# A change to a kernel

A Trainium2 kernel in raw Bass. Each change is traced through the code before it is run; then its result is given, and at the end why.

## The inputs

From the reference program:

~~~python
kernel_name = 'mk_dlrm_tower_d1_rec_r8_ce2d71'
~~~

The reference program's inputs, by name, type and shape:

~~~text
dense_ctx: float32 [512, 16]
ids: int32 [512, 27]
tbl_0: float32 [1000, 128]
tbl_1: float32 [125000, 128]
tbl_2: float32 [1250, 128]
tbl_3: float32 [1250, 128]
tbl_4: float32 [1250, 128]
tbl_5: float32 [12500, 128]
tbl_6: float32 [1000, 128]
tbl_7: float32 [1000, 128]
tbl_8: float32 [12500, 128]
tbl_9: float32 [12500, 128]
tbl_10: float32 [1000, 128]
tbl_11: float32 [12500, 128]
tbl_12: float32 [12500, 128]
tbl_13: float32 [1000, 128]
tbl_14: float32 [1000, 128]
tbl_15: float32 [12500, 128]
tbl_16: float32 [1250, 128]
tbl_17: float32 [1000, 128]
tbl_18: float32 [1250, 128]
tbl_19: float32 [12500, 128]
tbl_20: float32 [1250, 128]
tbl_21: float32 [12500, 128]
tbl_22: float32 [1250, 128]
tbl_23: float32 [1250, 128]
tbl_24: float32 [1250, 128]
tbl_25: float32 [1250, 128]
tbl_26: float32 [1250, 128]
W_top1: float32 [367, 512]
b_top1: float32 [512]
W_top2: float32 [512, 256]
b_top2: float32 [256]
W_top3: float32 [256, 1]
~~~

## The kernel

This version passes the check below.

~~~python
import concourse.bass as bass
from concourse import mybir
from contextlib import ExitStack
VOCAB = [1000, 125000, 1250, 1250, 1250, 12500, 1000, 1000, 12500, 12500, 1000, 12500, 12500, 1000, 1000,
         12500, 1250, 1000, 1250, 12500, 1250, 12500, 1250, 1250, 1250, 1250, 1250]
NF = len(VOCAB)
P = 128
BATCH = 512
BT = BATCH // P
FP = 32
S = 4
NG = P // S
JQ = 4
NC = (NF + JQ - 1) // JQ
JW = NC * JQ
IN = NF - 1
WIDE = (S - 1) * FP + IN
NI = [min(JQ * (c + 1) - 1, IN) for c in range(NC)]
ROW0 = [sum(NI[:c]) for c in range(NC + 1)]
ZR = ROW0[NC]
DENSE = 16
H1, H2 = 512, 256
M1, M2 = H1 // P, H2 // P
ONEHOT_ROWS = 1000
NO = 7
ONEHOT = [f for f in range(NF) if VOCAB[f] == ONEHOT_ROWS][:NO]
KT = 8
KP = ONEHOT_ROWS // KT
GATHER = [f for f in range(NF) if f not in ONEHOT]
NO0 = 7
ORDER = GATHER + ONEHOT[::-1]
NGA = [NF - NO0, NF - NO]
CH = 4
CHUNKS = [[list(range(a, min(a + CH, NGA[b // 2]))) for a in range(0, NGA[b // 2], CH)] for b in range(BT)]
CHUNK0 = [sum(len(CHUNKS[a]) for a in range(b)) for b in range(BT + 1)]
UNITS = [(0, t) for t in range(NO0)] + [(1, t) for t in range(NO)]
HALF = BATCH // 2
KG = 2
GROUPS = KT // KG
RING = 5
WARM = 13
AHEAD = 2
RAW = 3
SETS = 8
SQ = NG // SETS
EARLY = 1
FILL = {
    0: dict(first=(1, 1), second=(1, 1), layer1=(1, 1), layer2=(0, 1), layer3=(0, 1)),
    1: dict(first=(1, 1), second=(1, 1), layer1=(1, 1), layer2=(0, 1), layer3=(0, 1)),
    2: dict(first=(0, 1), second=(0, 1), layer1=(0, 1), layer2=(0, 1), layer3=(0, 1)),
    3: dict(first=(0, 0), second=(0, 0), layer1=(0, 0), layer2=(0, 0), layer3=(0, 0)),
}
def order():
    units = [("look_up", u, 0) for u in range(len(UNITS))]
    chunks = [[("rows", b, c) for c in range(len(CHUNKS[b]))] for b in range(BT)] + [[]]
    def take(queue, n):
        taken = queue[:n]
        del queue[:n]
        return taken
    out = take(units, 2)
    while len(units) > NO:
        out += take(units, 1) + take(chunks[0], 1)
    for _ in range(EARLY):
        out += take(units, 1) + take(chunks[0], 1)
    out += chunks[0]
    for b in range(BT):
        out += [("dots", b, h) for h in range(SETS)]
        for stage in ("first", "second", "layer1", "layer2", "layer3"):
            n_units, n_chunks = FILL[b][stage]
            out += take(units, n_units) + take(chunks[b + 1], n_chunks)
            out.append((stage, b, 0))
        if b == 1:
            out += units
        out += chunks[b + 1]
    return out
ORDER_OF_STAGES = order()
def compare_ahead(stages):
    units = [x for x in stages if x[0] == "look_up"]
    out = [units[0]]
    for x in stages:
        if x[0] != "look_up":
            out.append(x)
        elif x != units[-1]:
            out.append(units[units.index(x) + 1])
    return out
def tower(nc, tables, gather_ids, onehot_ids, constants, dense_t, w1, b1, w2, b2, w3, y):
    fp32, fp32r, fp16, i32 = mybir.dt.float32, mybir.dt.float32r, mybir.dt.float16, mybir.dt.int32
    ALU = mybir.AluOpType
    ACT = mybir.ActivationFunctionType
    with ExitStack() as ctx:
        def sb(name, shape, dt):
            return ctx.enter_context(nc.sbuf_tensor(name, shape, dt))
        def sem(name):
            return ctx.enter_context(nc.semaphore(name))
        ids_sb = sb("ids_sb", [P, BT, NF], i32)
        consts = sb("consts", [P, P + 1], fp32)
        ident, minus_row0 = consts[:, 0:P], consts[:, P:P + 1]
        warm = sb("warm", [P, BATCH], mybir.dt.bfloat16)
        w1_sb = sb("w1_sb", [P, JQ, H1], fp32)
        b1_sb = sb("b1_sb", [P, M1], fp32)
        w2_sb = sb("w2_sb", [P, M1, H2], fp32)
        b2_sb = sb("b2_sb", [P, M2], fp32)
        w3_sb = sb("w3_sb", [P, M2], fp32)
        rows = sb("rows", [P, 2, NGA[0], P], fp32)
        rowsT = sb("rowsT", [P, BATCH, FP], fp32)
        raw = sb("raw", [KP, RAW, KT * P], fp32)
        top = sb("top", [KP, NO, KT * P], fp32r)
        low = sb("low", [KP, NO, KT * P], fp32r)
        raw_ids = sb("raw_ids", [P, RAW, BATCH], i32)
        ids_wide = sb("ids_wide", [KP, NO, BATCH], fp16)
        hot = sb("hot", [KP, RING, KG, HALF], fp32r)
        dots = sb("dots", [WIDE, JW, NG], fp32)
        dotsQ = sb("dotsQ", [P, S, ZR], fp32)
        dotsT = sb("dotsT", [P, JQ, BATCH], fp32)
        h1 = sb("h1", [P, M1, P], fp32)
        h2 = sb("h2", [P, M2, P], fp32)
        y_sb = sb("y_sb", [1, BATCH], fp32)
        ps = ctx.enter_context(nc.psum_tensor("ps", [P, 8, 512], fp32))
        TR = [0, 1]
        DOT = [4, 5]
        Q0, Q1 = 6, 7
        FIRST = [(Q0, (0, 1, 2)), (Q1, (3, 4)), (DOT[0], (5,)), (DOT[1], (6,))]
        HID = [DOT[0], DOT[1], Q0, Q1]
        def acc(u):
            return ps[:, Q1 if u < NO0 and u % 2 else 2, 0:HALF]
        ids_in = sem("ids_in")
        consts_in = sem("consts_in")
        raw_ids_in = [sem(f"raw_ids_in{t}") for t in range(NO)]
        mlp_in = sem("mlp_in")
        raw_in = [sem(f"raw_in{t}") for t in range(NO)]
        rows_in = [[sem(f"rows_in{b}_{c}") for c in range(len(CHUNKS[b]))] for b in range(BT)]
        warm_ready = sem("warm_ready")
        pads_zero = sem("pads_zero")
        ids_stored = sem("ids_stored")
        top_ready = sem("top_ready")
        low_ready = sem("low_ready")
        hot_ready = sem("hot_ready")
        hot_used = sem("hot_used")
        acc_stored = sem("acc_stored")
        tr_ready = sem("tr_ready")
        tr_stored = sem("tr_stored")
        dots_ready = sem("dots_ready")
        dots_dve_stored = sem("dots_dve_stored")
        dots_act_stored = sem("dots_act_stored")
        q_ready = sem("q_ready")
        q_dve_stored = sem("q_dve_stored")
        q_act_stored = sem("q_act_stored")
        z_ready = sem("z_ready")
        z_dve_stored = sem("z_dve_stored")
        z_act_stored = sem("z_act_stored")
        h1_ready = sem("h1_ready")
        h1_dve_stored = sem("h1_dve_stored")
        h1_act_stored = sem("h1_act_stored")
        h2_ready = sem("h2_ready")
        h2_dve_stored = sem("h2_dve_stored")
        h2_act_stored = sem("h2_act_stored")
        y_ready = sem("y_ready")
        y_stored = sem("y_stored")
        y_out = sem("y_out")
        block = ctx.enter_context(nc.Block())
        @block.sync
        def _(sp):
            def load_ids(t):
                sp.dma_start(raw_ids[:, t % RAW, :], onehot_ids[t:t + 1, :].broadcast_to([P, BATCH])).then_inc(raw_ids_in[t], 16)
            def load_table(t):
                src = tables[ONEHOT[t]].rearrange("(p k) d -> p (k d)", k=KT)
                for a, b in ((0, 120), (120, KP)):
                    sp.dma_start(raw[a:b, t % RAW, :], src[a:b, :]).then_inc(raw_in[t], 16)
            sp.dma_start(ids_sb[:], gather_ids).then_inc(ids_in, 16)
            load_table(0)
            for t in range(1, NO):
                if t >= RAW:
                    sp.wait_ge(ids_stored, t - RAW + 1)
                load_ids(t)
                if t >= RAW:
                    sp.wait_ge(low_ready, t - RAW + 1)
                load_table(t)
            sp.wait_ge(acc_stored, NO0)
            for q in range(JQ):
                sp.dma_start(w1_sb[:, q, :], w1[:, q, :]).then_inc(mlp_in, 16)
            for dst, src in ((b1_sb[:], b1), (w2_sb[:], w2), (b2_sb[:], b2), (w3_sb[:], w3),
                             (dotsT[ZR:ZR + DENSE, 0, :], dense_t)):
                sp.dma_start(dst, src).then_inc(mlp_in, 16)
            sp.wait_ge(y_stored, BT)
            sp.dma_start(y, y_sb[:]).then_inc(y_out, 16)
            sp.wait_ge(y_out, 16)
        @block.gpsimd
        def _(pool):
            pool.wait_ge(ids_in, 16)
            for b in range(BT):
                for c, chunk in enumerate(CHUNKS[b]):
                    if b >= 2:
                        pool.wait_ge(tr_ready, CHUNK0[b - 2] + c + 1)
                    for n in chunk:
                        f = ORDER[n]
                        nc.gpsimd.indirect_dma_start(
                            out=rows[:, b % 2, n, :], out_offset=None, in_=tables[f],
                            in_offset=bass.IndirectOffsetOnAxis(ap=ids_sb[:, b, f:f + 1], axis=0),
                        ).then_inc(rows_in[b][c], 16)
        @block.tensor
        def _(pe):
            def keep_warm(n):
                for _ in range(n):
                    nc.tensor.matmul(ps[:, DOT[0], :], warm[:, 0:P], warm[:], start=True, stop=True)
            def look_up(u):
                half, t = UNITS[u]
                if half == 0 or t >= NO0:
                    pe.wait_ge(top_ready, t + 1)
                    pe.wait_ge(low_ready, t + 1)
                if u >= 2:
                    pe.wait_ge(acc_stored, u - 1 if u < NO0 else u)
                for k in range(KT):
                    i, n = divmod(u * KT + k, KG)
                    if n == 0:
                        pe.wait_ge(hot_ready, i + 1)
                    hot_k = hot[:, i % RING, n, :]
                    nc.tensor.matmul(acc(u), top[:, t, k * P:(k + 1) * P], hot_k, start=(k == 0), stop=False)
                    last = nc.tensor.matmul(acc(u), low[:, t, k * P:(k + 1) * P], hot_k, start=False,
                                            stop=(k == KT - 1))
                    if n == KG - 1:
                        last.then_inc(hot_used, 1)
            def transpose_rows(b, c):
                i = CHUNK0[b] + c
                if i == 0:
                    pe.wait_ge(consts_in, 16)
                pe.wait_ge(rows_in[b][c], 16 * len(CHUNKS[b][c]))
                if i >= 2:
                    pe.wait_ge(tr_stored, i - 1)
                for n, f in enumerate(CHUNKS[b][c]):
                    last = nc.tensor.transpose(ps[:, TR[i % 2], n * P:(n + 1) * P], rows[:, b % 2, f, :], ident)
                last.then_inc(tr_ready, 1)
            def multiply_rows(b, h):
                i = b * SETS + h
                if h == 0:
                    pe.wait_ge(pads_zero, b // 2 + 1)
                    pe.wait_ge(tr_stored, CHUNK0[b + 1])
                    pe.wait_ge(acc_stored, len(UNITS) if b >= 2 else NO0)
                if i >= 2:
                    pe.wait_ge(dots_dve_stored, i - 1)
                    pe.wait_ge(dots_act_stored, i - 1)
                for g in range(SQ):
                    at = b * P + (h * SQ + g) * S
                    four = rowsT[:, at:at + S, :]
                    out = ps[0:WIDE, DOT[i % 2], g * S * JW:(g + 1) * S * JW].rearrange("p (s j) -> p s j", s=S)
                    last = nc.tensor.matmul(out, four.rearrange("p s f -> p (s f)")[:, 0:WIDE], four[:, :, 0:JW],
                                            start=True, stop=True)
                last.then_inc(dots_ready, 1)
            def first_transposes(b):
                pe.wait_ge(dots_dve_stored, (b + 1) * SETS)
                pe.wait_ge(dots_act_stored, (b + 1) * SETS)
                if b:
                    pe.wait_ge(y_stored, b)
                for bank, sets in FIRST:
                    for n, c in enumerate(sets):
                        last = nc.tensor.transpose(ps[:, bank, n * P:n * P + WIDE],
                                                   dots[:, c * JQ:(c + 1) * JQ, :].rearrange("p q g -> p (q g)"),
                                                   ident[0:WIDE, 0:WIDE])
                    last.then_inc(q_ready, 1)
            def second_transposes(b):
                pe.wait_ge(q_dve_stored, b + 1)
                pe.wait_ge(q_act_stored, b + 1)
                for bank, pair in ((Q0, (0, 1)), (Q1, (2, 3))):
                    for n, s in enumerate(pair):
                        last = nc.tensor.transpose(ps[0:ZR, bank, n * P:(n + 1) * P], dotsQ[:, s, :], ident)
                    last.then_inc(z_ready, 1)
            def layer1(b):
                if b == 0:
                    pe.wait_ge(mlp_in, (JQ + 5) * 16)
                for m in range(M1):
                    for q in range(JQ):
                        if m == 0:
                            pe.wait_ge(z_dve_stored, JQ * b + q + 1)
                            pe.wait_ge(z_act_stored, JQ * b + q + 1)
                        k = ZR + DENSE if q == 0 else ZR
                        last = nc.tensor.matmul(ps[:, HID[m], 0:P], w1_sb[0:k, q, m * P:(m + 1) * P],
                                                dotsT[0:k, q, b * P:(b + 1) * P], start=(q == 0), stop=(q == JQ - 1))
                    last.then_inc(h1_ready, 1)
            def layer2(b):
                seen = 0
                for m, k in ((0, 0), (0, 1), (0, 2), (1, 0), (0, 3), (1, 1), (1, 2), (1, 3)):
                    if k == seen:
                        pe.wait_ge((h1_dve_stored, h1_act_stored)[k % 2], 2 * b + k // 2 + 1)
                        seen += 1
                    last = nc.tensor.matmul(ps[:, HID[m], 0:P], w2_sb[:, k, m * P:(m + 1) * P],
                                            h1[:, k, :], start=(k == 0), stop=(k == M1 - 1))
                    if k == M1 - 1:
                        last.then_inc(h2_ready, 1)
            def layer3(b):
                for k in range(M2):
                    pe.wait_ge((h2_dve_stored, h2_act_stored)[k], b + 1)
                    last = nc.tensor.matmul(ps[0:1, Q0, 0:P], w3_sb[:, k:k + 1], h2[:, k, :],
                                            start=(k == 0), stop=(k == M2 - 1))
                last.then_inc(y_ready, 1)
            pe.wait_ge(warm_ready, 1)
            keep_warm(WARM)
            for stage, b, n in ORDER_OF_STAGES:
                if stage == "look_up":
                    look_up(b)
                elif stage == "rows":
                    transpose_rows(b, n)
                elif stage == "dots":
                    multiply_rows(b, n)
                elif stage == "first":
                    first_transposes(b)
                elif stage == "second":
                    second_transposes(b)
                elif stage == "layer1":
                    layer1(b)
                elif stage == "layer2":
                    layer2(b)
                else:
                    layer3(b)
        def store_dots(copy, b, h, lanes):
            for s in lanes:
                part = slice(s * FP, min((s + 1) * FP, WIDE))
                src = ps[part, DOT[(b * SETS + h) % 2], 0:SQ * S * JW].rearrange(
                    "p (g s j) -> p j g s", g=SQ, s=S)[:, :, :, s]
                last = copy(dots[part, :, h * SQ:(h + 1) * SQ], src)
            return last
        def store_first(wait, copy, b, places):
            for place in places:
                bank, sets = FIRST[place]
                wait(q_ready, len(FIRST) * b + place + 1)
                for n, c in enumerate(sets):
                    src = ps[:, bank, n * P:(n + 1) * P].rearrange("p (s i) -> p s i", s=S)
                    last = copy(dotsQ[:, :, ROW0[c]:ROW0[c + 1]], src[:, :, 0:NI[c]])
            return last
        def store_second(copy, b, pair, q):
            src = ps[0:ZR, (Q0, Q1)[pair], 0:2 * P].rearrange("p (s q g) -> p q s g", s=2, q=JQ)
            dst = dotsT[0:ZR, :, b * P + pair * 2 * NG:b * P + (pair + 1) * 2 * NG]
            return copy(dst.rearrange("p q (s g) -> p q s g", s=2)[:, q], src[:, q])
        @block.scalar
        def _(act):
            def take_top(t):
                act.wait_ge(raw_in[t], 32)
                nc.scalar.copy(top[:, t, :], raw[:, t % RAW, :]).then_inc(top_ready, 1)
            def store_ids(t):
                act.wait_ge(raw_ids_in[t], 16)
                nc.scalar.activation(ids_wide[:, t, :], raw_ids[0:KP, t % RAW, :], ACT.Identity,
                                     bias=minus_row0[0:KP]).then_inc(ids_stored, 1)
            def look_up(u):
                half, t = UNITS[u]
                if u + AHEAD < NO:
                    store_ids(u + AHEAD)
                    take_top(u + AHEAD)
                act.wait_ge(hot_used, (u + 1) * GROUPS)
                nc.scalar.copy(rowsT[:, half * HALF:(half + 1) * HALF, NF - 1 - t], acc(u)).then_inc(acc_stored, 1)
            def store_rows(b, c):
                i = CHUNK0[b] + c
                act.wait_ge(tr_ready, i + 1)
                n, w = CHUNKS[b][c][0], len(CHUNKS[b][c])
                src = ps[:, TR[i % 2], 0:w * P].rearrange("p (f s) -> p s f", f=w)
                nc.scalar.copy(rowsT[:, b * P:(b + 1) * P, n:n + w], src).then_inc(tr_stored, 1)
            act.dma_start(raw_ids[:, 0, :], onehot_ids[0:1, :].broadcast_to([P, BATCH])).then_inc(raw_ids_in[0], 16)
            act.dma_start(consts[:], constants).then_inc(consts_in, 16)
            act.wait_ge(consts_in, 16)
            for t in range(AHEAD):
                store_ids(t)
                take_top(t)
            for stage, b, n in ORDER_OF_STAGES:
                if stage == "look_up":
                    look_up(b)
                elif stage == "rows":
                    store_rows(b, n)
                elif stage == "dots":
                    act.wait_ge(dots_ready, b * SETS + n + 1)
                    store_dots(nc.scalar.copy, b, n, (2, 3)).then_inc(dots_act_stored, 1)
                elif stage == "first":
                    store_first(act.wait_ge, nc.scalar.copy, b, (1, 3)).then_inc(q_act_stored, 1)
                elif stage == "second":
                    act.wait_ge(z_ready, 2 * b + 2)
                    for q in range(JQ):
                        store_second(nc.scalar.copy, b, 1, q).then_inc(z_act_stored, 1)
                elif stage == "layer1":
                    for m in (1, 3):
                        act.wait_ge(h1_ready, M1 * b + m + 1)
                        nc.scalar.activation(h1[:, m, :], ps[:, HID[m], 0:P],
                                             ACT.Relu, bias=b1_sb[:, m:m + 1]).then_inc(h1_act_stored, 1)
                elif stage == "layer2":
                    act.wait_ge(h2_ready, M2 * b + 2)
                    nc.scalar.activation(h2[:, 1, :], ps[:, HID[1], 0:P],
                                         ACT.Relu, bias=b2_sb[:, 1:2]).then_inc(h2_act_stored, 1)
        @block.vector
        def _(dve):
            def take_low(t):
                dve.wait_ge(top_ready, t + 1)
                nc.vector.tensor_tensor(low[:, t, :], raw[:, t % RAW, :], top[:, t, :],
                                        ALU.subtract).then_inc(low_ready, 1)
            def look_up(u):
                if 0 < u < NO:
                    take_low(u)
                if u < NO:
                    dve.wait_ge(ids_stored, u + 1)
                half, t = UNITS[u]
                ids = ids_wide[:, t, half * HALF:(half + 1) * HALF]
                for k in range(KT):
                    i, n = divmod(u * KT + k, KG)
                    if n == 0 and i >= RING:
                        dve.wait_ge(hot_used, i - RING + 1)
                    last = nc.vector.tensor_scalar(hot[:, i % RING, n, :], ids, float(k), None,
                                                   ALU.is_equal)
                    if n == KG - 1:
                        last.then_inc(hot_ready, 1)
                if u == 0:
                    take_low(0)
            def zero_pads(half):
                nc.vector.memset(rowsT[:, half * HALF:(half + 1) * HALF, NF:FP], 0.0).then_inc(pads_zero, 1)
            nc.vector.memset(warm[:], 0.0).then_inc(warm_ready, 1)
            zero_pads(0)
            for stage, b, n in compare_ahead(ORDER_OF_STAGES):
                if stage == "look_up":
                    look_up(b)
                elif stage == "dots":
                    dve.wait_ge(dots_ready, b * SETS + n + 1)
                    store_dots(nc.vector.tensor_copy, b, n, (0, 1)).then_inc(dots_dve_stored, 1)
                elif stage == "first":
                    store_first(dve.wait_ge, nc.vector.tensor_copy, b, (0, 2)).then_inc(q_dve_stored, 1)
                elif stage == "second":
                    dve.wait_ge(z_ready, 2 * b + 1)
                    for q in range(JQ):
                        store_second(nc.vector.tensor_copy, b, 0, q).then_inc(z_dve_stored, 1)
                elif stage == "layer1":
                    for m in (0, 2):
                        dve.wait_ge(h1_ready, M1 * b + m + 1)
                        nc.vector.tensor_scalar(h1[:, m, :], ps[:, HID[m], 0:P], b1_sb[:, m:m + 1], 0.0,
                                                ALU.add, ALU.max).then_inc(h1_dve_stored, 1)
                elif stage == "layer2":
                    dve.wait_ge(h2_ready, M2 * b + 1)
                    nc.vector.tensor_scalar(h2[:, 0, :], ps[:, HID[0], 0:P],
                                            b2_sb[:, 0:1], 0.0, ALU.add, ALU.max).then_inc(h2_dve_stored, 1)
                elif stage == "layer3":
                    if b == 0:
                        zero_pads(1)
                    dve.wait_ge(y_ready, b + 1)
                    nc.vector.tensor_copy(y_sb[:, b * P:(b + 1) * P], ps[0:1, Q0, 0:P]).then_inc(y_stored, 1)
def kernel(**inputs):
    import numpy as np
    import concourse.bacc as bacc
    from concourse.bass_utils import run_bass_kernel_spmd
    ids = np.asarray(inputs["ids"]).reshape(BT, S, NG, NF).transpose(2, 1, 0, 3).reshape(P, BT, NF)
    onehot_ids = ids[:, :, ONEHOT].transpose(2, 1, 0).reshape(NO, BATCH)
    w_top1 = np.asarray(inputs["W_top1"])
    w1 = np.zeros((P, JQ, H1), w_top1.dtype)
    for j in range(1, NF):
        for i in range(j):
            a, c = sorted((ORDER[i], ORDER[j]))
            w1[ROW0[j // JQ] + i, j % JQ] = w_top1[a * NF - a * (a + 1) // 2 + c - a - 1]
    w1[ZR:ZR + DENSE, 0] = w_top1[NF * (NF - 1) // 2:]
    args = {
        "gather_ids": ids,
        "onehot_ids": onehot_ids,
        "constants": np.concatenate([np.eye(P), -KT * np.arange(P)[:, None]], 1).astype(np.float32),
        "dense_t": np.asarray(inputs["dense_ctx"]).T,
        "w1": w1,
        "b1": np.asarray(inputs["b_top1"]).reshape(M1, P).T,
        "w2": np.asarray(inputs["W_top2"]).reshape(M1, P, H2).transpose(1, 0, 2),
        "b2": np.asarray(inputs["b_top2"]).reshape(M2, P).T,
        "w3": np.asarray(inputs["W_top3"]).reshape(M2, P).T,
    }
    nc = bacc.Bacc("TRN2", target_bir_lowering=False, num_devices=1)
    arrays = {}
    def dram(name, a):
        arrays[name] = np.ascontiguousarray(a)
        return nc.dram_tensor(name, arrays[name].shape, mybir.dt.from_np(arrays[name].dtype), kind="ExternalInput").ap()
    tables = [dram(f"tbl_{f}", inputs[f"tbl_{f}"]) for f in range(NF)]
    args = {name: dram(name, a) for name, a in args.items()}
    y = nc.dram_tensor("y", (1, BATCH), mybir.dt.float32, kind="ExternalOutput").ap()
    tower(nc, tables, y=y, **args)
    r = run_bass_kernel_spmd(nc, [arrays], core_ids=[0])
    return r.results[0]["y"].reshape(BATCH, 1)
~~~

## The check

Each version is built for the chip and then run in the instruction-level simulator with its race detector on. The run must end, and the outputs must be finite and agree with the reference within bounds. A version can fail by a data race, a semaphore race, a deadlock, NaN or inf, wrong values, a read of memory that it has not written, or a refusal by the build. The simulator fills memory that was never written with NaN and refuses most reads of bytes that still belong to an earlier tile.

## Change 1, to the kernel above

~~~diff
--- before.py
+++ after.py
@@ -10,45 +10,50 @@
 FP = 32
 S = 4
 NG = P // S
-JQ = 4
-NC = (NF + JQ - 1) // JQ
-JW = NC * JQ
+JQ = 3
+NC = NF // JQ
 IN = NF - 1
 WIDE = (S - 1) * FP + IN
 NI = [min(JQ * (c + 1) - 1, IN) for c in range(NC)]
 ROW0 = [sum(NI[:c]) for c in range(NC + 1)]
 ZR = ROW0[NC]
 DENSE = 16
+DENSE_PRODUCTS = ((0, 0), (0, 1), (1, 0), (1, 1), (0, 2), (2, 0))
 H1, H2 = 512, 256
 M1, M2 = H1 // P, H2 // P
-ONEHOT_ROWS = 1000
-NO = 7
-ONEHOT = [f for f in range(NF) if VOCAB[f] == ONEHOT_ROWS][:NO]
-KT = 8
-KP = ONEHOT_ROWS // KT
+KP = 125
+SMALL = [f for f in range(NF) if VOCAB[f] == 1000]
+LARGER = [f for f in range(NF) if VOCAB[f] == 1250][:1]
+ONEHOT = SMALL + LARGER
+KT = [VOCAB[f] // KP for f in ONEHOT]
+NO, NO0 = len(ONEHOT), len(SMALL)
+TILE0 = [sum(KT[:t]) if t < NO0 else 2 * KT[0] * (t - NO0) for t in range(NO)]
 GATHER = [f for f in range(NF) if f not in ONEHOT]
-NO0 = 7
 ORDER = GATHER + ONEHOT[::-1]
 NGA = [NF - NO0, NF - NO]
 CH = 4
 CHUNKS = [[list(range(a, min(a + CH, NGA[b // 2]))) for a in range(0, NGA[b // 2], CH)] for b in range(BT)]
+CHUNKS[-1][-1:] = [CHUNKS[-1][-1][:-1], CHUNKS[-1][-1][-1:]]
 CHUNK0 = [sum(len(CHUNKS[a]) for a in range(b)) for b in range(BT + 1)]
 UNITS = [(0, t) for t in range(NO0)] + [(1, t) for t in range(NO)]
 HALF = BATCH // 2
 KG = 2
-GROUPS = KT // KG
+GROUP0 = [sum(KT[t] // KG for _, t in UNITS[:u]) for u in range(len(UNITS) + 1)]
 RING = 5
 WARM = 13
 AHEAD = 2
+SPLIT_AT = [t - AHEAD if t < NO0 else NO0 + 2 * (t - NO0) + 4 for t in range(NO)]
+ROWS = 6
 RAW = 3
 SETS = 8
 SQ = NG // SETS
 EARLY = 1
+ALTERNATE = NO0 + EARLY
 FILL = {
-    0: dict(first=(1, 1), second=(1, 1), layer1=(1, 1), layer2=(0, 1), layer3=(0, 1)),
-    1: dict(first=(1, 1), second=(1, 1), layer1=(1, 1), layer2=(0, 1), layer3=(0, 1)),
-    2: dict(first=(0, 1), second=(0, 1), layer1=(0, 1), layer2=(0, 1), layer3=(0, 1)),
-    3: dict(first=(0, 0), second=(0, 0), layer1=(0, 0), layer2=(0, 0), layer3=(0, 0)),
+    0: dict(first=(1, 1, 0), second=(1, 1, 0), layer1=(1, 1, 0), layer2=(1, 2, 0), layer3=(0, 0, 1)),
+    1: dict(first=(1, 1, 0), second=(1, 1, 0), layer1=(1, 1, 0), layer2=(0, 2, 0), layer3=(0, 0, 1)),
+    2: dict(first=(0, 2, 0), second=(0, 1, 0), layer1=(0, 1, 0), layer2=(0, 2, 0), layer3=(0, 0, 1)),
+    3: dict(first=(0, 0, 0), second=(0, 0, 0), layer1=(0, 0, 0), layer2=(0, 0, 0), layer3=(0, 0, 0)),
 }
 def order():
     units = [("look_up", u, 0) for u in range(len(UNITS))]
@@ -63,17 +68,20 @@
     for _ in range(EARLY):
         out += take(units, 1) + take(chunks[0], 1)
     out += chunks[0]
+    sets = [[("dots", b, h) for h in range(SETS)] for b in range(BT)] + [[]]
     for b in range(BT):
-        out += [("dots", b, h) for h in range(SETS)]
+        out += sets[b]
         for stage in ("first", "second", "layer1", "layer2", "layer3"):
-            n_units, n_chunks = FILL[b][stage]
-            out += take(units, n_units) + take(chunks[b + 1], n_chunks)
+            n_units, n_chunks, n_sets = FILL[b][stage]
+            out += take(units, n_units) + take(chunks[b + 1], n_chunks) + take(sets[b + 1], n_sets)
             out.append((stage, b, 0))
         if b == 1:
             out += units
         out += chunks[b + 1]
     return out
 ORDER_OF_STAGES = order()
+def count_before(kind, stage):
+    return sum(x[0] == kind for x in ORDER_OF_STAGES[:ORDER_OF_STAGES.index(stage)])
 def compare_ahead(stages):
     units = [x for x in stages if x[0] == "look_up"]
     out = [units[0]]
@@ -83,8 +91,9 @@
         elif x != units[-1]:
             out.append(units[units.index(x) + 1])
     return out
-def tower(nc, tables, gather_ids, onehot_ids, constants, dense_t, w1, b1, w2, b2, w3, y):
+def tower(nc, tables, gather_ids, onehot_ids, minus_first_rows, identity, dense_t, w_dense, w1, b1, w2, b2, w3, y):
     fp32, fp32r, fp16, i32 = mybir.dt.float32, mybir.dt.float32r, mybir.dt.float16, mybir.dt.int32
+    bf16 = mybir.dt.bfloat16
     ALU = mybir.AluOpType
     ACT = mybir.ActivationFunctionType
     with ExitStack() as ctx:
@@ -93,40 +102,51 @@
         def sem(name):
             return ctx.enter_context(nc.semaphore(name))
         ids_sb = sb("ids_sb", [P, BT, NF], i32)
-        consts = sb("consts", [P, P + 1], fp32)
-        ident, minus_row0 = consts[:, 0:P], consts[:, P:P + 1]
-        warm = sb("warm", [P, BATCH], mybir.dt.bfloat16)
-        w1_sb = sb("w1_sb", [P, JQ, H1], fp32)
+        ident = sb("ident", [P, P], fp32)
+        minus_row0 = sb("minus_row0", [P, 2], fp32)
+        scratch = sb("scratch", [P, 1], bf16)
+        warm = sb("warm", [P, BATCH], bf16)
+        w1_sb = sb("w1_sb", [ZR, JQ, H1], fp32)
+        parts = sb("parts", [2 * DENSE, 3, BATCH], bf16)
+        denseK = sb("denseK", [len(DENSE_PRODUCTS) * DENSE, BATCH], bf16)
+        w_denseK = sb("w_denseK", [len(DENSE_PRODUCTS) * DENSE, H1], bf16)
         b1_sb = sb("b1_sb", [P, M1], fp32)
         w2_sb = sb("w2_sb", [P, M1, H2], fp32)
         b2_sb = sb("b2_sb", [P, M2], fp32)
         w3_sb = sb("w3_sb", [P, M2], fp32)
-        rows = sb("rows", [P, 2, NGA[0], P], fp32)
+        rows = sb("rows", [P, ROWS, CH, P], fp32)
         rowsT = sb("rowsT", [P, BATCH, FP], fp32)
-        raw = sb("raw", [KP, RAW, KT * P], fp32)
-        top = sb("top", [KP, NO, KT * P], fp32r)
-        low = sb("low", [KP, NO, KT * P], fp32r)
+        raw = sb("raw", [KP, RAW, max(KT) * P], fp32)
+        top = sb("top", [KP, sum(KT[:NO0]), P], fp32r)
+        low = sb("low", [KP, sum(KT[:NO0]), P], fp32r)
         raw_ids = sb("raw_ids", [P, RAW, BATCH], i32)
         ids_wide = sb("ids_wide", [KP, NO, BATCH], fp16)
         hot = sb("hot", [KP, RING, KG, HALF], fp32r)
-        dots = sb("dots", [WIDE, JW, NG], fp32)
-        dotsQ = sb("dotsQ", [P, S, ZR], fp32)
-        dotsT = sb("dotsT", [P, JQ, BATCH], fp32)
+        dots = sb("dots", [WIDE, 2, NF, NG], fp32)
+        dotsQ = sb("dotsQ", [JQ * NG, S, ZR], fp32)
+        dotsT = sb("dotsT", [ZR, JQ, BATCH], fp32)
+        dense = dotsT[0:2 * DENSE, 0, :]
+        rest = dotsT[0:2 * DENSE, 1, :]
         h1 = sb("h1", [P, M1, P], fp32)
         h2 = sb("h2", [P, M2, P], fp32)
         y_sb = sb("y_sb", [1, BATCH], fp32)
         ps = ctx.enter_context(nc.psum_tensor("ps", [P, 8, 512], fp32))
         TR = [0, 1]
         DOT = [4, 5]
+        Z0, Z1 = 2, 3
         Q0, Q1 = 6, 7
-        FIRST = [(Q0, (0, 1, 2)), (Q1, (3, 4)), (DOT[0], (5,)), (DOT[1], (6,))]
-        HID = [DOT[0], DOT[1], Q0, Q1]
+        FIRST = [(Q0, (0, 1, 2)), (Q1, (3, 4)), (Z0, (5, 6)), (Z1, (7, 8))]
+        HID = [Z0, Z1, Q0, Q1]
         def acc(u):
-            return ps[:, Q1 if u < NO0 and u % 2 else 2, 0:HALF]
+            return ps[:, DOT[0] if u >= ALTERNATE else Q1 if u % 2 else Z1, 0:HALF]
         ids_in = sem("ids_in")
-        consts_in = sem("consts_in")
+        ident_in = sem("ident_in")
+        row0_in = sem("row0_in")
         raw_ids_in = [sem(f"raw_ids_in{t}") for t in range(NO)]
         mlp_in = sem("mlp_in")
+        dense_in = sem("dense_in")
+        parts_ready = sem("parts_ready")
+        denseK_in = sem("denseK_in")
         raw_in = [sem(f"raw_in{t}") for t in range(NO)]
         rows_in = [[sem(f"rows_in{b}_{c}") for c in range(len(CHUNKS[b]))] for b in range(BT)]
         warm_ready = sem("warm_ready")
@@ -163,24 +183,37 @@
             def load_ids(t):
                 sp.dma_start(raw_ids[:, t % RAW, :], onehot_ids[t:t + 1, :].broadcast_to([P, BATCH])).then_inc(raw_ids_in[t], 16)
             def load_table(t):
-                src = tables[ONEHOT[t]].rearrange("(p k) d -> p (k d)", k=KT)
+                src = tables[ONEHOT[t]].rearrange("(p k) d -> p (k d)", k=KT[t])
                 for a, b in ((0, 120), (120, KP)):
-                    sp.dma_start(raw[a:b, t % RAW, :], src[a:b, :]).then_inc(raw_in[t], 16)
+                    sp.dma_start(raw[a:b, t % RAW, 0:KT[t] * P], src[a:b, :]).then_inc(raw_in[t], 16)
             sp.dma_start(ids_sb[:], gather_ids).then_inc(ids_in, 16)
             load_table(0)
-            for t in range(1, NO):
+            for t in range(1, NO0):
                 if t >= RAW:
                     sp.wait_ge(ids_stored, t - RAW + 1)
                 load_ids(t)
                 if t >= RAW:
                     sp.wait_ge(low_ready, t - RAW + 1)
                 load_table(t)
+                if t == 1:
+                    sp.dma_start(ident[:], identity).then_inc(ident_in, 16)
+            sp.dma_start(dotsT[0:DENSE, 0, :], dense_t).then_inc(dense_in, 16)
+            sp.dma_start(dotsT[DENSE:2 * DENSE, 0, :], w_dense).then_inc(dense_in, 16)
             sp.wait_ge(acc_stored, NO0)
             for q in range(JQ):
                 sp.dma_start(w1_sb[:, q, :], w1[:, q, :]).then_inc(mlp_in, 16)
-            for dst, src in ((b1_sb[:], b1), (w2_sb[:], w2), (b2_sb[:], b2), (w3_sb[:], w3),
-                             (dotsT[ZR:ZR + DENSE, 0, :], dense_t)):
+            for dst, src in ((b1_sb[:], b1), (w2_sb[:], w2), (b2_sb[:], b2), (w3_sb[:], w3)):
                 sp.dma_start(dst, src).then_inc(mlp_in, 16)
+            sp.wait_ge(parts_ready, 1)
+            for n, (a, b) in enumerate(DENSE_PRODUCTS):
+                rows_n = slice(n * DENSE, (n + 1) * DENSE)
+                sp.dma_start(denseK[rows_n, :], parts[0:DENSE, a, :]).then_inc(denseK_in, 16)
+                sp.dma_start(w_denseK[rows_n, :], parts[DENSE:2 * DENSE, b, :]).then_inc(denseK_in, 16)
+            for t in range(NO0, NO):
+                sp.wait_ge(ids_stored, t - RAW + 1)
+                load_ids(t)
+                sp.wait_ge(low_ready, t - RAW + 1)
+                load_table(t)
             sp.wait_ge(y_stored, BT)
             sp.dma_start(y, y_sb[:]).then_inc(y_out, 16)
             sp.wait_ge(y_out, 16)
@@ -189,12 +222,13 @@
             pool.wait_ge(ids_in, 16)
             for b in range(BT):
                 for c, chunk in enumerate(CHUNKS[b]):
-                    if b >= 2:
-                        pool.wait_ge(tr_ready, CHUNK0[b - 2] + c + 1)
-                    for n in chunk:
+                    i = CHUNK0[b] + c
+                    if i >= ROWS:
+                        pool.wait_ge(tr_ready, i - ROWS + 1)
+                    for k, n in enumerate(chunk):
                         f = ORDER[n]
                         nc.gpsimd.indirect_dma_start(
-                            out=rows[:, b % 2, n, :], out_offset=None, in_=tables[f],
+                            out=rows[:, i % ROWS, k, :], out_offset=None, in_=tables[f],
                             in_offset=bass.IndirectOffsetOnAxis(ap=ids_sb[:, b, f:f + 1], axis=0),
                         ).then_inc(rows_in[b][c], 16)
         @block.tensor
@@ -207,42 +241,54 @@
                 if half == 0 or t >= NO0:
                     pe.wait_ge(top_ready, t + 1)
                     pe.wait_ge(low_ready, t + 1)
-                if u >= 2:
-                    pe.wait_ge(acc_stored, u - 1 if u < NO0 else u)
-                for k in range(KT):
-                    i, n = divmod(u * KT + k, KG)
+                if u < ALTERNATE:
+                    if u >= 2:
+                        pe.wait_ge(acc_stored, u - 1)
+                else:
+                    if u > ALTERNATE:
+                        pe.wait_ge(acc_stored, u)
+                    sets = count_before("dots", ("look_up", u, 0))
+                    if sets:
+                        pe.wait_ge(dots_dve_stored, (sets - 1) // 2 * 2 + 1)
+                        pe.wait_ge(dots_act_stored, (sets - 1) // 2 * 2 + 1)
+                for k in range(KT[t]):
+                    i, n = GROUP0[u] + k // KG, k % KG
                     if n == 0:
                         pe.wait_ge(hot_ready, i + 1)
                     hot_k = hot[:, i % RING, n, :]
-                    nc.tensor.matmul(acc(u), top[:, t, k * P:(k + 1) * P], hot_k, start=(k == 0), stop=False)
-                    last = nc.tensor.matmul(acc(u), low[:, t, k * P:(k + 1) * P], hot_k, start=False,
-                                            stop=(k == KT - 1))
+                    nc.tensor.matmul(acc(u), top[:, TILE0[t] + k, :], hot_k, start=(k == 0), stop=False)
+                    last = nc.tensor.matmul(acc(u), low[:, TILE0[t] + k, :], hot_k, start=False,
+                                            stop=(k == KT[t] - 1))
                     if n == KG - 1:
                         last.then_inc(hot_used, 1)
             def transpose_rows(b, c):
                 i = CHUNK0[b] + c
                 if i == 0:
-                    pe.wait_ge(consts_in, 16)
+                    pe.wait_ge(ident_in, 16)
                 pe.wait_ge(rows_in[b][c], 16 * len(CHUNKS[b][c]))
                 if i >= 2:
                     pe.wait_ge(tr_stored, i - 1)
-                for n, f in enumerate(CHUNKS[b][c]):
-                    last = nc.tensor.transpose(ps[:, TR[i % 2], n * P:(n + 1) * P], rows[:, b % 2, f, :], ident)
+                for n in range(len(CHUNKS[b][c])):
+                    last = nc.tensor.transpose(ps[:, TR[i % 2], n * P:(n + 1) * P], rows[:, i % ROWS, n, :], ident[:])
                 last.then_inc(tr_ready, 1)
             def multiply_rows(b, h):
                 i = b * SETS + h
                 if h == 0:
                     pe.wait_ge(pads_zero, b // 2 + 1)
                     pe.wait_ge(tr_stored, CHUNK0[b + 1])
+                if h == 0:
                     pe.wait_ge(acc_stored, len(UNITS) if b >= 2 else NO0)
+                units = count_before("look_up", ("dots", b, h))
+                if i % 2 == 0 and units > ALTERNATE:
+                    pe.wait_ge(acc_stored, units)
                 if i >= 2:
                     pe.wait_ge(dots_dve_stored, i - 1)
                     pe.wait_ge(dots_act_stored, i - 1)
                 for g in range(SQ):
                     at = b * P + (h * SQ + g) * S
                     four = rowsT[:, at:at + S, :]
-                    out = ps[0:WIDE, DOT[i % 2], g * S * JW:(g + 1) * S * JW].rearrange("p (s j) -> p s j", s=S)
-                    last = nc.tensor.matmul(out, four.rearrange("p s f -> p (s f)")[:, 0:WIDE], four[:, :, 0:JW],
+                    out = ps[0:WIDE, DOT[i % 2], g * S * NF:(g + 1) * S * NF].rearrange("p (s j) -> p s j", s=S)
+                    last = nc.tensor.matmul(out, four.rearrange("p s f -> p (s f)")[:, 0:WIDE], four[:, :, 0:NF],
                                             start=True, stop=True)
                 last.then_inc(dots_ready, 1)
             def first_transposes(b):
@@ -252,8 +298,8 @@
                     pe.wait_ge(y_stored, b)
                 for bank, sets in FIRST:
                     for n, c in enumerate(sets):
-                        last = nc.tensor.transpose(ps[:, bank, n * P:n * P + WIDE],
-                                                   dots[:, c * JQ:(c + 1) * JQ, :].rearrange("p q g -> p (q g)"),
+                        last = nc.tensor.transpose(ps[0:JQ * NG, bank, n * P:n * P + WIDE],
+                                                   dots[:, b % 2, c * JQ:(c + 1) * JQ, :].rearrange("p q g -> p (q g)"),
                                                    ident[0:WIDE, 0:WIDE])
                     last.then_inc(q_ready, 1)
             def second_transposes(b):
@@ -261,19 +307,22 @@
                 pe.wait_ge(q_act_stored, b + 1)
                 for bank, pair in ((Q0, (0, 1)), (Q1, (2, 3))):
                     for n, s in enumerate(pair):
-                        last = nc.tensor.transpose(ps[0:ZR, bank, n * P:(n + 1) * P], dotsQ[:, s, :], ident)
+                        last = nc.tensor.transpose(ps[0:ZR, bank, n * JQ * NG:(n + 1) * JQ * NG], dotsQ[:, s, :], ident[0:JQ * NG, 0:JQ * NG])
                     last.then_inc(z_ready, 1)
             def layer1(b):
                 if b == 0:
-                    pe.wait_ge(mlp_in, (JQ + 5) * 16)
+                    pe.wait_ge(mlp_in, (JQ + 4) * 16)
                 for m in range(M1):
                     for q in range(JQ):
                         if m == 0:
                             pe.wait_ge(z_dve_stored, JQ * b + q + 1)
                             pe.wait_ge(z_act_stored, JQ * b + q + 1)
-                        k = ZR + DENSE if q == 0 else ZR
-                        last = nc.tensor.matmul(ps[:, HID[m], 0:P], w1_sb[0:k, q, m * P:(m + 1) * P],
-                                                dotsT[0:k, q, b * P:(b + 1) * P], start=(q == 0), stop=(q == JQ - 1))
+                        nc.tensor.matmul(ps[:, HID[m], 0:P], w1_sb[:, q, m * P:(m + 1) * P],
+                                         dotsT[:, q, b * P:(b + 1) * P], start=(q == 0), stop=False)
+                    if b == 0 and m == 0:
+                        pe.wait_ge(denseK_in, 2 * len(DENSE_PRODUCTS) * 16)
+                    last = nc.tensor.matmul(ps[:, HID[m], 0:P], w_denseK[:, m * P:(m + 1) * P],
+                                            denseK[:, b * P:(b + 1) * P], start=False, stop=True)
                     last.then_inc(h1_ready, 1)
             def layer2(b):
                 seen = 0
@@ -313,37 +362,41 @@
         def store_dots(copy, b, h, lanes):
             for s in lanes:
                 part = slice(s * FP, min((s + 1) * FP, WIDE))
-                src = ps[part, DOT[(b * SETS + h) % 2], 0:SQ * S * JW].rearrange(
+                src = ps[part, DOT[(b * SETS + h) % 2], 0:SQ * S * NF].rearrange(
                     "p (g s j) -> p j g s", g=SQ, s=S)[:, :, :, s]
-                last = copy(dots[part, :, h * SQ:(h + 1) * SQ], src)
+                last = copy(dots[part, b % 2, :, h * SQ:(h + 1) * SQ], src)
             return last
         def store_first(wait, copy, b, places):
             for place in places:
                 bank, sets = FIRST[place]
                 wait(q_ready, len(FIRST) * b + place + 1)
                 for n, c in enumerate(sets):
-                    src = ps[:, bank, n * P:(n + 1) * P].rearrange("p (s i) -> p s i", s=S)
+                    src = ps[0:JQ * NG, bank, n * P:(n + 1) * P].rearrange("p (s i) -> p s i", s=S)
                     last = copy(dotsQ[:, :, ROW0[c]:ROW0[c + 1]], src[:, :, 0:NI[c]])
             return last
         def store_second(copy, b, pair, q):
-            src = ps[0:ZR, (Q0, Q1)[pair], 0:2 * P].rearrange("p (s q g) -> p q s g", s=2, q=JQ)
+            src = ps[0:ZR, (Q0, Q1)[pair], 0:2 * JQ * NG].rearrange("p (s q g) -> p q s g", s=2, q=JQ)
             dst = dotsT[0:ZR, :, b * P + pair * 2 * NG:b * P + (pair + 1) * 2 * NG]
             return copy(dst.rearrange("p q (s g) -> p q s g", s=2)[:, q], src[:, q])
         @block.scalar
         def _(act):
             def take_top(t):
                 act.wait_ge(raw_in[t], 32)
-                nc.scalar.copy(top[:, t, :], raw[:, t % RAW, :]).then_inc(top_ready, 1)
+                if t >= NO0:
+                    act.wait_ge(hot_used, GROUP0[NO0 + 2 * (t - NO0) + 2])
+                nc.scalar.copy(top[:, TILE0[t]:TILE0[t] + KT[t], :].rearrange("p k d -> p (k d)"),
+                               raw[:, t % RAW, 0:KT[t] * P]).then_inc(top_ready, 1)
             def store_ids(t):
                 act.wait_ge(raw_ids_in[t], 16)
                 nc.scalar.activation(ids_wide[:, t, :], raw_ids[0:KP, t % RAW, :], ACT.Identity,
-                                     bias=minus_row0[0:KP]).then_inc(ids_stored, 1)
+                                     bias=minus_row0[0:KP, t // NO0:t // NO0 + 1]).then_inc(ids_stored, 1)
             def look_up(u):
                 half, t = UNITS[u]
-                if u + AHEAD < NO:
-                    store_ids(u + AHEAD)
-                    take_top(u + AHEAD)
-                act.wait_ge(hot_used, (u + 1) * GROUPS)
+                for t_next in range(AHEAD, NO):
+                    if SPLIT_AT[t_next] == u:
+                        store_ids(t_next)
+                        take_top(t_next)
+                act.wait_ge(hot_used, GROUP0[u + 1])
                 nc.scalar.copy(rowsT[:, half * HALF:(half + 1) * HALF, NF - 1 - t], acc(u)).then_inc(acc_stored, 1)
             def store_rows(b, c):
                 i = CHUNK0[b] + c
@@ -351,9 +404,11 @@
                 n, w = CHUNKS[b][c][0], len(CHUNKS[b][c])
                 src = ps[:, TR[i % 2], 0:w * P].rearrange("p (f s) -> p s f", f=w)
                 nc.scalar.copy(rowsT[:, b * P:(b + 1) * P, n:n + w], src).then_inc(tr_stored, 1)
+            act.dma_start(minus_row0[:], minus_first_rows).then_inc(row0_in, 16)
             act.dma_start(raw_ids[:, 0, :], onehot_ids[0:1, :].broadcast_to([P, BATCH])).then_inc(raw_ids_in[0], 16)
-            act.dma_start(consts[:], constants).then_inc(consts_in, 16)
-            act.wait_ge(consts_in, 16)
+            act.wait_ge(warm_ready, 1)
+            nc.scalar.activation(scratch[:], warm[:, 0:1], ACT.Identity)
+            act.wait_ge(row0_in, 16)
             for t in range(AHEAD):
                 store_ids(t)
                 take_top(t)
@@ -384,17 +439,28 @@
         def _(dve):
             def take_low(t):
                 dve.wait_ge(top_ready, t + 1)
-                nc.vector.tensor_tensor(low[:, t, :], raw[:, t % RAW, :], top[:, t, :],
-                                        ALU.subtract).then_inc(low_ready, 1)
+                tiles = slice(TILE0[t], TILE0[t] + KT[t])
+                nc.vector.tensor_tensor(low[:, tiles, :].rearrange("p k d -> p (k d)"), raw[:, t % RAW, 0:KT[t] * P],
+                                        top[:, tiles, :].rearrange("p k d -> p (k d)"), ALU.subtract).then_inc(low_ready, 1)
+            def split_dense(step):
+                if step == 0:
+                    dve.wait_ge(dense_in, 32)
+                    nc.vector.tensor_copy(parts[:, 0, :], dense)
+                elif step == 1:
+                    nc.vector.tensor_tensor(rest, dense, parts[:, 0, :], ALU.subtract)
+                elif step == 2:
+                    nc.vector.tensor_copy(parts[:, 1, :], rest)
+                elif step == 3:
+                    nc.vector.tensor_tensor(parts[:, 2, :], rest, parts[:, 1, :], ALU.subtract).then_inc(parts_ready, 1)
             def look_up(u):
-                if 0 < u < NO:
-                    take_low(u)
-                if u < NO:
-                    dve.wait_ge(ids_stored, u + 1)
                 half, t = UNITS[u]
+                if u and (half == 0 or t >= NO0):
+                    take_low(t)
+                if half == 0 or t >= NO0:
+                    dve.wait_ge(ids_stored, t + 1)
                 ids = ids_wide[:, t, half * HALF:(half + 1) * HALF]
-                for k in range(KT):
-                    i, n = divmod(u * KT + k, KG)
+                for k in range(KT[t]):
+                    i, n = GROUP0[u] + k // KG, k % KG
                     if n == 0 and i >= RING:
                         dve.wait_ge(hot_used, i - RING + 1)
                     last = nc.vector.tensor_scalar(hot[:, i % RING, n, :], ids, float(k), None,
@@ -413,6 +479,8 @@
                 elif stage == "dots":
                     dve.wait_ge(dots_ready, b * SETS + n + 1)
                     store_dots(nc.vector.tensor_copy, b, n, (0, 1)).then_inc(dots_dve_stored, 1)
+                    if b == 0:
+                        split_dense(n)
                 elif stage == "first":
                     store_first(dve.wait_ge, nc.vector.tensor_copy, b, (0, 2)).then_inc(q_dve_stored, 1)
                 elif stage == "second":
@@ -440,17 +508,18 @@
     ids = np.asarray(inputs["ids"]).reshape(BT, S, NG, NF).transpose(2, 1, 0, 3).reshape(P, BT, NF)
     onehot_ids = ids[:, :, ONEHOT].transpose(2, 1, 0).reshape(NO, BATCH)
     w_top1 = np.asarray(inputs["W_top1"])
-    w1 = np.zeros((P, JQ, H1), w_top1.dtype)
+    w1 = np.zeros((ZR, JQ, H1), w_top1.dtype)
     for j in range(1, NF):
         for i in range(j):
             a, c = sorted((ORDER[i], ORDER[j]))
             w1[ROW0[j // JQ] + i, j % JQ] = w_top1[a * NF - a * (a + 1) // 2 + c - a - 1]
-    w1[ZR:ZR + DENSE, 0] = w_top1[NF * (NF - 1) // 2:]
     args = {
         "gather_ids": ids,
         "onehot_ids": onehot_ids,
-        "constants": np.concatenate([np.eye(P), -KT * np.arange(P)[:, None]], 1).astype(np.float32),
+        "identity": np.eye(P, dtype=np.float32),
+        "minus_first_rows": -np.outer(np.arange(P), (KT[0], KT[-1])).astype(np.float32),
         "dense_t": np.asarray(inputs["dense_ctx"]).T,
+        "w_dense": w_top1[NF * (NF - 1) // 2:],
         "w1": w1,
         "b1": np.asarray(inputs["b_top1"]).reshape(M1, P).T,
         "w2": np.asarray(inputs["W_top2"]).reshape(M1, P, H2).transpose(1, 0, 2),
~~~

### Trace

1. The hunks in order.
- Constants: `JQ=3`, `NC=9`, `IN=26`, `WIDE=122`; `NI=[2,5,8,11,14,17,20,23,26]`, so `ZR=126`. `SMALL` holds fields 0, 6, 7, 10, 13, 14, 17, so `NO0=7`; `LARGER=[2]`, `NO=8`, `KT=[8]*7+[10]`, `TILE0=[0,8,…,48,0]`. `NGA=[20,19]`, `SPLIT_AT[7]=11`, `ROWS=6`, `ALTERNATE=8`. The last chunk of block 3 is split.
- `order()`: one `dots` stage of block b+1 moves ahead of `layer3` of block b; `count_before` is new.
- SBUF: new `ident`, `minus_row0`, `scratch`, `parts`, `denseK`, `w_denseK`; `rows` becomes a ring; `dots` gets two halves; `dense` and `rest` alias `dotsT`.
- PSUM: `Z0,Z1=2,3` enter `FIRST` and `HID`; `acc` uses banks 3, 7, 4.
- Semaphores: `ident_in`, `row0_in`, `dense_in`, `parts_ready`, `denseK_in`.
- SP: dense loads, SBUF-to-SBUF copies, a late load of table 7.
- Pool: ring index and `tr_ready` wait.
- PE: new waits in `look_up` and `multiply_rows`; a bf16 matmul closes each `layer1` group.
- ACT: `take_top` wait, dummy activation. DVE: `split_dense`. Host: new arrays.

2. SBUF bytes per partition, after against before: `w1_sb` 6144/8192, `rows` 12288/20480, `raw` 15360/12288, `ids_wide` 8192/7168, `dots` 6912/3584, `dotsQ` about 2016/1760, `dotsT` 6144/8192, `parts` 3072, `denseK` and `w_denseK` 2048. `top` and `low` stay at 28672 each. The net change is about +500 bytes. The new total: 432+512+8+2+1024+6144+3072+1024+1024+16+4096+8+8+12288+65536+15360+28672+28672+6144+8192+10240+6912+2016+6144+2048+1024+2048 = 212666. The Trainium skill, "SBUF — State Buffer", gives about 208 KiB usable, which leaves a few hundred bytes at most. Its alignment rule asks only for element size, which costs 2 bytes after `scratch`. Rounding every tensor up to 32 bytes would add about 134, which still fits. The allocator is not printed, so no refusal follows from these lines.

3. The gather map. `GATHER` now has 19 fields and `ORDER[19]` is field 2. Blocks 0 and 1 gather n=0..19, including field 2. Blocks 2 and 3 gather 19 and get column `NF-1-7=19` from unit 14. Chunk counts are 5, 5, 5, 6, so `CHUNK0=[0,5,10,15,21]`. Slot `i % 6` is refilled after `tr_ready >= i-5`, the increment of the transposes of chunk i-6. Ring reuse is ordered.

4. The stage order: u0, u1, u2, r00, u3, r01, u4, r02, u5, r03, u6, r04, u7, dots(0,0..7), u8, r10, first0, u9, r11, second0, u10, r12, layer1 0, u11, r13, r14, layer2 0, dots(1,0), layer3 0, dots(1,1..7), u12, r20, first1, u13, r21, second1, u14, r22, layer1 1, r23, r24, layer2 1, dots(2,0), layer3 1, and so on. Every chunk precedes the first dots of its block, so `tr_stored >= CHUNK0[b+1]` can be met.

5. `split_dense` on DVE. It is called with n=0..7 after each `store_dots` of block 0.
- Step 0 writes `parts[:, 0, :]` from `dense` after `dve.wait_ge(dense_in, 32)`, with no increment attached.
- DVE then waits for `dots_ready >= 2`, runs two `store_dots` copies, and step 1 reads `parts[:, 0, :]` and writes `rest`.
- Step 2 reads `rest`. Step 3 reads `rest` and `parts[:, 1, :]`.

Does any semaphore order step 0 before step 1? `dots_ready=2` comes from `multiply_rows(0,1)`, which has i=1 and waits on no DVE semaphore. The only chain through DVE is `dots_dve_stored`, incremented by the `store_dots` copy issued before the split step.
- For step 2: `dots_ready=3` needs `dots_dve_stored >= 1`, raised before step 0 was issued. It covers neither step 0 nor step 1.
- For step 3: `dots_ready=4` needs `dots_dve_stored >= 2`, raised by the copy issued after step 0 but before step 1. It does not cover steps 1 and 2, whose outputs step 3 reads.

So each read-after-write has no semaphore edge from writer to reader. The Trainium skill, "VectorE: DVE Perf Modes", states that a same-engine read-after-write is not made safe by the drain and that the compiler treats it as needing a semaphore. It also reports that one intervening DVE op removed the stale read in measurement. Two copies intervene here, so stale values on the chip are unlikely. That is a measured effect, not an edge a race detector can count. The accesses are unordered by semaphores on every schedule.

6. The aliasing of `dotsT`. `store_second` of block 0 on ACT writes `dotsT[0:126, :, 64:128]` after `z_ready`. That follows PE's wait `dots_dve_stored >= 8`, raised by DVE copies issued after split step 3. This edge depends on DVE completing in queue order; the steps sit four stages earlier. SP reads `parts` after `parts_ready`, attached to step 3 only. The operands start at partition 0 on both inputs and are legal.

7. Bank 4 as the accumulator for u ≥ 8.
- u8: sets=8, waits both dots semaphores ≥ 7, the copy of dots(0,6), the last user of bank 4. u12: sets=16, ≥ 15, likewise.
- dots(1,0): i=8, units=12, waits `acc_stored >= 12`. dots(1,2) repeats it.
- dots(0,0) follows u7 in bank 7 and touches only bank 4, so there is no clash. first0 writes bank 7 after `dots_act_stored >= 8`, issued on ACT after the copy of u7.

These close.

8. Banks 2 and 3.
- first b writes Z0 and Z1 after `y_stored >= b`, which follows layer3 and its waits on both `h2` copies.
- layer1 writes them after the `z` semaphores, which follow `q_dve_stored` and `q_act_stored`.
- layer2 restarts bank 2 after `h1_dve_stored` and bank 3 at step (1,0), after the k=1 wait on `h1_act_stored`.
- layer3 writes Q0 after the k=2 wait of layer2.

Each reuse has its wait.

9. Table 7. `GROUP0[9]=36`, so `take_top(7)` overwrites tiles 0..9 after u7 and u8 have consumed tables 0 and 1. It runs in ACT's u11. DVE issues u14 at the place of u13, after `top_ready >= 8`, then `take_low(7)`. SP waits on `parts_ready`, `ids_stored >= 5` and `low_ready >= 5`, all reached early. Slot 7%3=1 last held table 4, covered by those counts. The bias column `7//7=1` is -10p. The `hot_used` ring wait i-4 at group 56 needs 52, the end of u12. No cycle appears.

10. Remaining counts. `mlp_in` gets 3+4 DMAs, 112, matching `(JQ+4)*16`. `denseK_in` gets 12 DMAs, 192. A dots output spans 4·4·27=432 columns, within a bank. The six bf16 products drop only third-order terms. `scratch` reads `warm` after `warm_ready`.

11. Weighing. Banks, rings, counts and values close. Space fits only narrowly, so a refusal by the build is possible but not shown. The chain in `split_dense` reads its own engine's fresh writes with no semaphore edge, early in block 0 and on every schedule. The forecast is a data race there, first on `parts[:, 0, :]`. A pass follows if intervening instructions count as ordering.

Verdict before the run: it fails with a data race (chance of passing: 40 in 100).

### Result

The version failed with a data race.

~~~text
RaceCondition: Single-core race (core 0)
READ(parts) without proper synchronization with prior op WRITE(parts) which is DVE instruction #84, but this READ is only synchronized with DVE instructions through #73.
Prior Instruction I-1688 : DVE TensorCopy wait:S[dense_in]>=32 out=[dt.bfloat16@parts_set:[[1536, 32], [1, 512]]] in=[dt.float32@dotsT_set:[[1536, 32], [1, 512]]] 
Current Instruction I-1692 : DVE TensorTensor out=[dt.float32@dotsT_set+512:[[1536, 32], [1, 512]]] in=[dt.float32@dotsT_set:[[1536, 32], [1, 512]], dt.bfloat16@parts_set:[[1536, 32], [1, 512]]] op=AluOpType.subtract 
~~~

## Trying a fix

Step 5 found this: I-1688 is split step 0, DVE #84, writing parts; I-1692 is step 1, covered only through #73. Each later step also reads an uncovered result, parts or rest. A completion semaphore along the whole chain supplies the three edges directly and keeps the interleaving.

~~~diff
--- before.py
+++ after.py
@@ -147,4 +147,5 @@
         dense_in = sem("dense_in")
         parts_ready = sem("parts_ready")
+        split_stored = sem("split_stored")
         denseK_in = sem("denseK_in")
         raw_in = [sem(f"raw_in{t}") for t in range(NO)]
@@ -446,10 +447,13 @@
                 if step == 0:
                     dve.wait_ge(dense_in, 32)
-                    nc.vector.tensor_copy(parts[:, 0, :], dense)
+                    nc.vector.tensor_copy(parts[:, 0, :], dense).then_inc(split_stored, 1)
                 elif step == 1:
-                    nc.vector.tensor_tensor(rest, dense, parts[:, 0, :], ALU.subtract)
+                    dve.wait_ge(split_stored, 1)
+                    nc.vector.tensor_tensor(rest, dense, parts[:, 0, :], ALU.subtract).then_inc(split_stored, 1)
                 elif step == 2:
-                    nc.vector.tensor_copy(parts[:, 1, :], rest)
+                    dve.wait_ge(split_stored, 2)
+                    nc.vector.tensor_copy(parts[:, 1, :], rest).then_inc(split_stored, 1)
                 elif step == 3:
+                    dve.wait_ge(split_stored, 3)
                     nc.vector.tensor_tensor(parts[:, 2, :], rest, parts[:, 1, :], ALU.subtract).then_inc(parts_ready, 1)
             def look_up(u):
~~~

Steps 0, 1 and 2 each raise split_stored once, and the next step waits for exactly that count, so every reader follows its writer. Each increment comes from an instruction already issued, so no cycle arises, and one more semaphore takes no tensor space. The later overwrite of dotsT is ordered through dots_dve_stored. The build has accepted this tensor layout. The remaining risk is a second race or a value error that the first stop hid. Chance of passing: 88 in 100.

The patched version passed the check.

The pass confirms that the three edges through `split_stored` end the reported race, and that no second fault lay behind it in the simulator; the patched version was not run on a chip. The patch cures the fault. It gives up no stage or overlap of the change, only the freedom for a split step to start before the previous one completes. The edges of steps 2 and 3 were not tested alone.

## Why change 1 failed

The deciding rule, which the message applies: on VectorE a read after a write needs a wait that covers the writer or an explicit drain, and queue order or other compute instructions in between do not count. Before the change nothing here needed one: `dense_t` reached `dotsT` by DMA, counted in `mlp_in`.

The Trainium skill, "VectorE: DVE Perf Modes", says the compiler wants such a semaphore, but also that one intervening DVE op removed the stale read in measurement. Two `store_dots` copies intervene here, so likely only the checker objects; this was not run on a chip.

The trace in hindsight. Step 5 decided it, naming the writer, reader and buffer.

Step 2 has two false numbers. In "`dotsQ` about 2016/1760", the old `ZR` is 3+7+11+15+19+23+26 = 104, so the old size is 1664. "about +500 bytes" recounts to +614. The total 212666 and the rounding of 134 hold. Step 10's "only third-order terms" is incomplete: the product of parts (2, 2), which is of fourth order, is dropped too.

Step 2 rested on the unprinted allocator; the run reached the simulator, so the space fits. Step 11's doubt is settled: the intervening instructions do not count as ordering for the checker. Step 6 relied on DVE completing in queue order for the `dotsT` alias. The patched version leaves the code of that alias alone and passed, in the simulator only; its new waits also order the split steps among themselves. No second fault showed.

To carry over. When a change adds a chain of VectorE instructions in raw Bass where each reads what an earlier one wrote, check that every reader waits, directly or through other engines, for an increment by its writer or by a compute instruction issued after that writer on the same engine, or that an explicit drain stands between them. Other compute instructions in between, or waits met by increments issued before the write, give the race detector no edge.
